# A change to a kernel

A Trainium2 kernel in raw Bass. Each change is traced through the code before it is run; then its result is given, and at the end why.

## The inputs

From the reference program:

~~~python
kernel_name = 'mk_vit_tower_cls_d1_tok_img1024_r4_c0a0ec'
~~~

The reference program's inputs, by name, type and shape:

~~~text
x: float32 [128, 3, 64, 64]
cls_tok: float32 [1, 1, 256]
L0_tok_W: float32 [256, 768]
L0_tok_b: float32 [256]
L0_tok_pos_emb: float32 [16, 256]
L0_attn_wq: float32 [256, 256]
L0_attn_wk_a: float32 [64, 256]
L0_attn_wk_b: float32 [256, 64]
L0_attn_wv_a: float32 [64, 256]
L0_attn_wv_b: float32 [256, 64]
L0_attn_wo: float32 [256, 256]
L0_ffn_Wq: float32 [256, 1024]
L0_ffn_bq: float32 [1024]
L0_ffn_Wk: float32 [256, 1024]
L0_ffn_bk: float32 [1024]
L0_ffn_Wv: float32 [256, 1024]
L0_ffn_bv: float32 [1024]
L0_ffn_Wr: float32 [256, 16]
L0_ffn_br: float32 [16]
L0_ffn_Wo: float32 [256, 256]
L0_ffn_bo: float32 [256]
~~~

## The kernel

This version passes the check below. Parts that the changes do not touch are left out, as marked.

~~~python
from contextlib import ExitStack
import concourse.bass as bass
from concourse import mybir
ALU = mybir.AluOpType
ACT = mybir.ActivationFunctionType
AX_X = mybir.AxisListType.X
F32 = mybir.dt.float32
F16 = mybir.dt.float16
I32 = mybir.dt.int32
P = 128
B = 128
D = 256
KT = D // P
NPATCH = 16
NTOK = NPATCH + 1
PDIM = 768
PKT = PDIM // P
NH1, HD1 = 16, 16
NE, HD2 = 16, 64
NSLOT = 4
EPS = 1e-5
BANK = 512
QROW = 32
IPG = P // QROW
NGRP = B // IPG
CHUNKS = [[0]] + [[4 * c + 1 + i for i in range(4)] for c in range(NPATCH // 4)]
UG = 2
UI = UG * IPG
NU = NGRP // UG
HH = NH1 // 2
ROWH = HH * NTOK
TP = 8
TU = 8
PU = TP * TU
GU = PU // IPG
NV = -(-(B * NSLOT + NE * (TP - 1)) // TP // TU)
NTILE = NV * TU
NPAIR = NTILE * TP
XS, WS = 16.0, 64.0
CONSTS = {}
_at = 0
CST_FIRST = 0
for _name, _n in (("ident", P), ("own_head", HH), ("even", 1), ("odd", 1), ("eps", 1), ("eps_scaled", 1), ("cos", D), ("sin", D),
                  ("before", P), ("one", P), ("tri", NE * NE), ("tile_starts", B // TP), ("pair", NPAIR),
# ... lines 45 to 47 left out
    if _name == "sin":
        CST_FIRST = _at
NCONST = _at
def free(ap, *dims):
    return bass.AP(ap.tensor, ap.offset, [tuple(ap.ap[0])] + [tuple(d) for d in dims])
def flat(ap):
    return ap.rearrange("p a b -> p (a b)")
def build(nc, a, out, pair_rows):
    with ExitStack() as ctx:
        def sb(name, cols, dt=F32):
            return ctx.enter_context(nc.sbuf_tensor(name, [P, cols], dt))
        def sem(name):
            return ctx.enter_context(nc.semaphore(name))
        r1 = sb("r1", 2 * 2 * UI * ROWH + NGRP * D)
        xT = r1[:, 0:4 * PKT * 512].rearrange("p (c k n) -> p c k n", c=4, k=PKT)
        kx = r1[:, 0:4 * UI * ROWH].rearrange("p (u f n) -> p u f n", u=2, f=2)
        v1 = r1[:, 4 * UI * ROWH:].rearrange("p (g d) -> p g d", g=NGRP)
        _half = NTOK * D // 2
        xh = r1[:, 0:_half].bitcast(F16).rearrange("p (n d) -> p n d", n=NTOK)
        xl = r1[:, _half:2 * _half].bitcast(F16).rearrange("p (n d) -> p n d", n=NTOK)
        og = r1[:, 2 * _half:2 * _half + NSLOT * NTOK * HD2].rearrange("p (s n) -> p s n", s=NSLOT)
        og2 = r1[:, 0:NTOK * D].rearrange("p (n d) -> p n d", n=NTOK)
        ogT = r1[:, 4 * _half:4 * _half + 2 * D].rearrange("p (u d) -> p u d", u=2)
        r2 = sb("r2", 6144)
        tokw = r2[:, 0:PKT * D].rearrange("p (k d) -> p k d", k=PKT)
        xn = r2[:, 1536:1536 + 8 * D].rearrange("p (r d) -> p r d", r=8)
        xnT = r2[:, 3584:3584 + 2 * KT * 512].rearrange("p (u k n) -> p u k n", u=2, k=KT)
        wst = r2[:, 0:4 * 1536].rearrange("p (s n) -> p s n", s=4)
        v2 = r2[:, 0:2048].rearrange("p (u g d) -> p u g d", u=2, g=GU)
        o2 = r2[:, 2048:4096].rearrange("p (u g d) -> p u g d", u=2, g=GU)
        p2 = r2[:, 4096:5120].rearrange("p (u g q) -> p u g q", u=2, g=GU)
        p2T = r2[:, 5120:6144].rearrange("p (u g q) -> p u g q", u=2, g=GU)
        r3 = sb("r3", 2 * 2 * B * NTOK + B * QROW)
        qr = r3[:, 0:2 * B * NTOK].rearrange("p (f n) -> p f n", f=2)
        oT = qr
        kr = r3[:, 4352:8704].rearrange("p (f n) -> p f n", f=2)
        lat = r3[:, 8704:8704 + B * QROW]
        p1 = lat[:, 0:2048].rearrange("p (u b q) -> p u b q", u=2, b=32)
        p1T = lat[:, 2048:4096].rearrange("p (u b q) -> p u b q", u=2, b=32)
        xg = r3[:, 0:8192].bitcast(F16).rearrange("p (u k n) -> p u k n", u=2, k=2 * KT)
        q2 = r3[0:HD2, 8192:8192 + 2 * PU * NTOK].rearrange("p (u n) -> p u n", u=2)
        k2 = r3[0:HD2, 10368:10368 + 2 * PU * NTOK].rearrange("p (u n) -> p u n", u=2)
        h = sb("h", NTOK * D)[:, :].rearrange("p (n d) -> p n d", n=NTOK)
        wh = sb("wh", KT * NE * 192, F16)[:, :].rearrange("p (k e d) -> p k e d", k=KT, e=NE)
        wl = sb("wl", KT * NE * 192, F16)[:, :].rearrange("p (k e d) -> p k e d", k=KT, e=NE)
        wb = sb("wb", NE * 192, F16)[:, :].rearrange("p (e d) -> p e d", e=NE)
        ones = sb("ones", max(P, TP * NTOK), F16)
        ident16 = sb("ident16", P, F16)
        pairs_of = sb("pairs_of", NPAIR, F16)
        cst = sb("cst", NCONST)
        wq = sb("wq", KT * 2 * D)[:, :].rearrange("p (k t d) -> p k t d", k=KT, t=2)
        wlat = sb("wlat", KT * P)[:, :].rearrange("p (k d) -> p k d", k=KT)
        wk = sb("wk", 2 * D)[:, :].rearrange("p (t d) -> p t d", t=2)
        wv = sb("wv", D)
        wo1 = sb("wo1", KT * D)[:, :].rearrange("p (k d) -> p k d", k=KT)
        wo2 = sb("wo2", KT * D)[:, :].rearrange("p (k d) -> p k d", k=KT)
        wr = sb("wr", KT * NE)[:, :].rearrange("p (k e) -> p k e", k=KT)
        tokb = sb("tokb", D)
# ... lines 106 to 110 left out
        shift = sb("shift", NTOK)
        xs = sb("xs", 2 * D)[:, :].rearrange("p (u d) -> p u d", u=2)
        mx = sb("mx", 2 * 32)[:, :].rearrange("p (u b) -> p u b", u=2)
        rs = sb("rs", 2 * 32)[:, :].rearrange("p (u b) -> p u b", u=2)
        rinv = sb("rinv", 2 * 32)[:, :].rearrange("p (u b) -> p u b", u=2)
        odd_part = sb("odd_part", 2 * 136)[:, :].rearrange("p (f n) -> p f n", f=2)
        msumT = sb("msumT", KT * P)[:, :].rearrange("p (k n) -> p k n", k=KT)
        rt = r2[:, 2048:3584]
        warm = sb("warm", 1)
        idx = sb("idx", NSLOT, I32)
        heads = sb("heads", NTILE, I32)
        ps = ctx.enter_context(nc.psum_tensor("ps", [P, 8 * BANK], F32))
        def bank(i, lo=0, hi=BANK):
            return ps[:, i * BANK + lo:i * BANK + hi]
        def const(name):
            lo, hi = CONSTS[name]
            return cst[:, lo:hi]
        ident = const("ident")
        ld = {n: sem(f"ld_{n}") for n in
              ("tokw", "x0_0", "x0_1", "x0_2", "x0_3", "x1", "x2", "x3", "cst", "cst_rest", "cls", "pos0", "pos1", "tokb", "wq", "wlat", "wk", "wv",
               "wo1", "wo2", "wr", "bo", "w0", "w1", "w2", "w3", "w4", "w5")}
        ps_clear = sem("ps_clear")
        lat_clear = sem("lat_clear")
        p1_clear = sem("p1_clear")
        hb_ready = sem("hb_ready")
        embedded = sem("embedded")
        h_ready = sem("h_ready")
        st_ready = sem("st_ready")
        mv_ready = sem("mv_ready")
        sd_ready = sem("sd_ready")
        rstd_ready = sem("rstd_ready")
        xn_ready = sem("xn_ready")
        xn_turned = sem("xn_turned")
        xnT_ready = sem("xnT_ready")
        turning = sem("turning")
        rotated = sem("rotated")
        proj_in = sem("proj_in")
        proj_act = sem("proj_act")
        proj_dve = sem("proj_dve")
        lat_in = sem("lat_in")
        lat_ready = sem("lat_ready")
        v_in = sem("v_in")
        v_act = sem("v_act")
        v_dve = sem("v_dve")
# ... lines 155 to 168 left out
        w_low = sem("w_low")
        wo1_done = sem("wo1_done")
        h2_ready = sem("h2_ready")
        st2_ready = sem("st2_ready")
# ... lines 173 to 176 left out
        xs_ready = sem("xs_ready")
        xh_ready = sem("xh_ready")
        xl_ready = sem("xl_ready")
        small = sem("small")
        msum_done = sem("msum_done")
        msum_ready = sem("msum_ready")
        logits_done = sem("logits_done")
        nmax_ready = sem("nmax_ready")
        rexp_done = sem("rexp_done")
        route = sem("route")
        mask_ready = sem("mask_ready")
        ranks_done = sem("ranks_done")
        head_col = sem("head_col")
        head_row = sem("head_row")
        heads_ready = sem("heads_ready")
        pairs_ready = sem("pairs_ready")
        idx_ready = sem("idx_ready")
        hbo_ready = sem("hbo_ready")
        xg_clear = sem("xg_clear")
        p2_clear = sem("p2_clear")
        fill_done = sem("fill_done")
        fill_act = sem("fill_act")
        fill_dve = sem("fill_dve")
        qk_done = sem("qk_done")
        q2_ready = sem("q2_ready")
        k2_ready = sem("k2_ready")
        v2_in = sem("v2_in")
        v2_ready = sem("v2_ready")
        s2_done = sem("s2_done")
        mx2_ready = sem("mx2_ready")
        sub2_done = sem("sub2_done")
        exp2_done = sem("exp2_done")
        rs2_ready = sem("rs2_ready")
        rinv2_ready = sem("rinv2_ready")
        p2T_ready = sem("p2T_ready")
        pv2_done = sem("pv2_done")
        o2_ready = sem("o2_ready")
        o2_stored = [sem(f"o2_stored{i}") for i in range(2)]
        og_ready = [sem(f"og_ready{s}") for s in range(NSLOT)]
        og2_ready = sem("og2_ready")
# ... lines 217 to 221 left out
        def turned_pairs(c):
            return sum(-(-len(x) // 2) for x in CHUNKS[:c + 1])
        NPROJ = 4 * len(CHUNKS)
        HALF_PROJ = NPROJ // 2
        NFILL = 9
        FILL_ACT = [0, 2, 4, 6, 8]
        FILL_DVE = [1, 3, 5, 7]
        QK_ROUNDS = [range(0, 3), range(3, 6), range(6, TU)]
        TCOL = TP * NTOK
        block = ctx.enter_context(nc.Block())
        @block.sync
        def _(sp):
            def load(name, dst, src):
                sp.dma_start(dst, src).then_inc(ld[name], 16)
            load("cls", h[:, 0, :], a["cls"].partition_broadcast(P))
            load("tokw", tokw, a["tokw"])
            def patches(i):
                load(f"x0_{i}", xT[:, 0, :, P * i:P * i + P], a["x"][0, :, :, P * i:P * i + P])
# ... lines 240 to 253 left out
                load(f"x{c}", xT[:, c], a["x"][c])
            load("wv", wv[:, :], a["wv"])
            load("wo1", wo1, a["wo1"])
            load("wo2", wo2, a["wo2"])
            load("wr", wr, a["wr"])
            load("bo", bo[:, :], a["bo"].partition_broadcast(P))
            sp.wait_ge(lat_in, len(CHUNKS))
            sp.wait_ge(proj_in, NPROJ)
            for s in range(4):
                load(f"w{s}", wst[:, s, :], a["w"][s])
            for s in range(2):
                sp.wait_ge(w_low, s + 1)
                load(f"w{4 + s}", wst[:, s, :], a["w"][4 + s])
            for v in range(NV):
                sp.wait_ge(o2_ready, v + 1)
                rows = pair_rows[v * PU:(v + 1) * PU, :].rearrange("(g j) (q d) -> j q g d", j=IPG, q=NTOK)
                for j in range(IPG):
                    sp.dma_start(rows[j, 0:16], o2[QROW * j:QROW * j + 16, v % 2]).then_inc(o2_stored[v % 2], 16)
                for j in range(IPG):
                    sp.dma_start(rows[j, 16:17], o2[QROW * j + 16:QROW * j + 17, v % 2])\
                        .then_inc(o2_stored[v % 2], 16)
            for c in CHUNKS:
                sp.wait_ge(y_ready, c[-1] + 1)
                sp.dma_start(out[:, c[0]:c[-1] + 1, :], h[:, c[0]:c[-1] + 1, :]).then_inc(stored, 16)
            sp.wait_ge(stored, 16 * len(CHUNKS))
        @block.gpsimd
        def _(pool):
            pool.memset(lat, 0.0).then_inc(lat_clear, 1)
            pool.wait_ge(ld["tokb"], 16)
            pool.wait_ge(ld["pos0"], 16)
            def bias(n):
                pool.tensor_tensor(h[:, n, :], h[:, n, :], tokb[:, :], ALU.add).then_inc(hb_ready, 1)
            def rotate(w, i):
                pool.tensor_tensor(w[:, 0, :], w[:, 0, :], const("cos"), ALU.mult).then_inc(turning, 1)
                pool.tensor_tensor(w[:, 1, :], w[:, 1, :], const("sin"), ALU.mult).then_inc(turning, 1)
                pool.wait_ge(turning, 2 * i + 2)
                pool.tensor_tensor(w[:, 0, :], w[:, 0, :], w[:, 1, :], ALU.add).then_inc(rotated, 1)
            for n in CHUNKS[1]:
# ... lines 292 to 301 left out
                    bias(n)
            def expand(u):
                if u >= 2:
                    pool.wait_ge(s_done, u - 1)
                pool.tensor_tensor(
                    free(kx[:, u % 2, 0, :], (ROWH, UI), (NTOK, HH), (1, NTOK)),
                    free(kr[:, 0, UI * NTOK * u:], (NTOK, UI), (0, HH), (1, NTOK)),
                    free(const("own_head"), (0, UI), (1, HH), (0, NTOK)), ALU.mult).then_inc(kx0_ready, 1)
            def normalise(u):
                pool.wait_ge(rinv_ready, u + 1)
                pool.tensor_tensor(p1[:, u % 2, :, 0:NTOK], p1[:, u % 2, :, 0:NTOK],
                                   free(rinv[:, u % 2, :], (1, 32), (0, NTOK)), ALU.mult).then_inc(norm_done, 1)
            pool.wait_ge(proj_act, HALF_PROJ)
            pool.wait_ge(proj_dve, HALF_PROJ)
            pool.wait_ge(embedded, NPATCH)
            expand(0)
            expand(1)
            pool.wait_ge(v_in, NGRP // 4)
            pool.memset(p1, 0.0).then_inc(p1_clear, 1)
            for u in range(NU):
                if u + 2 < NU:
                    expand(u + 2)
                normalise(u)
            pool.wait_ge(wo1_done, NTOK)
            pool.memset(xg, 0.0).then_inc(xg_clear, 1)
            pool.memset(p2, 0.0).then_inc(p2_clear, 1)
            pool.wait_ge(ld["bo"], 16)
            pool.wait_ge(xs_ready, NTOK)
            for n in range(NTOK):
                pool.tensor_tensor(h[:, n, :], h[:, n, :], bo[:, :], ALU.add).then_inc(hbo_ready, 1)
            for i in range(2):
                pool.wait_ge(o2_stored[i], len(range(i, NV, 2)) * 8 * 16)
            pool.wait_ge(idx_ready, 1)
            for s in range(NSLOT):
                pool.indirect_dma_start(og[:, s, :], None, pair_rows,
                                        bass.IndirectOffsetOnAxis(ap=idx[:, s:s + 1], axis=0))\
                    .then_inc(og_ready[s], 16)
        @block.scalar
        def _(act):
            def turned(c, k):
                i = (turned_pairs(c - 1) if c else 0) + k
                act.wait_ge(xn_turned, i + 1)
                if c >= 2:
                    act.wait_ge(proj_in, 4 * (c - 2) + 2)
                    act.wait_ge(lat_in, c - 1)
                n = min(2, len(CHUNKS[c]) - 2 * k) * P
                nc.scalar.activation(free(xnT[:, c % 2, 0, 2 * P * k:], (512, KT), (1, n)),
                                     free(bank(2 + k), (256, KT), (1, n)), ACT.Copy).then_inc(xnT_ready, 1)
            def project_out(r):
                act.wait_ge(proj_in, r + 1)
                chunk = CHUNKS[r // 4]
                nc.scalar.activation(free((qr if r % 4 < 2 else kr)[:, r % 2, chunk[0]:], (1, len(chunk)), (NTOK, B)),
                                     free(bank(4 + r % 4), (P, len(chunk)), (1, P)), ACT.Copy).then_inc(proj_act, 1)
            act.wait_ge(ld["cst"], 16)
            act.wait_ge(lat_clear, 1)
            def deviation(n):
                act.wait_ge(mv_ready, n + 1)
                nc.scalar.activation(sd[:, n:n + 1], mv[:, n, 1:2], ACT.Sqrt, bias=const("eps")).then_inc(sd_ready, 1)
            def latents_out(c):
                chunk = CHUNKS[c]
                act.wait_ge(lat_in, c + 1)
                for g in range(UG):
                    nc.scalar.activation(
                        free(lat[:, chunk[0] + P * g:], (1, len(chunk)), (QROW * UI, NU), (QROW, IPG)),
                        free(bank(2, g), (P, len(chunk)), (UI, NU), (UG, IPG)), ACT.Copy).then_inc(lat_ready, 1)
            deviation(0)
            for c in range(1, len(CHUNKS) + 1):
# ... lines 369 to 382 left out
            def v1_out(r):
                act.wait_ge(v_in, r + 1)
                nc.scalar.activation(free(v1[:, 2 * r, :], (1, BANK)), bank(4 + r % 4), ACT.Copy).then_inc(v_act, 1)
            def expand(u):
                if u >= 2:
                    act.wait_ge(s_done, u - 1)
                for e in range(HH):
                    lo = CONSTS["own_head"][0] + e
                    nc.scalar.activation(free(kx[:, u % 2, 1, e * NTOK:], (ROWH, UI), (1, NTOK)),
                                         free(kr[:, 1, UI * NTOK * u:], (NTOK, UI), (1, NTOK)), ACT.Copy,
                                         scale=cst[:, lo:lo + 1]).then_inc(kx1_ready, 1)
# ... lines 394 to 403 left out
            def odd_heads(u):
                act.wait_ge(pv_done, IPG * (u + 1))
                if u >= 1:
                    act.wait_ge(oT_ready, 2 * u)
                nc.scalar.activation(free(odd_part[:, 0, :], (136, 2), (NTOK, UI), (1, NTOK)),
                                     free(bank(4 + 2 * (u % 2), NTOK), (2 * NTOK, 2), (P, UI), (1, NTOK)),
                                     ACT.Copy, scale=const("odd")).then_inc(odd_ready, 1)
            def split_high(s):
                act.wait_ge(ld[f"w{s}"], 16)
                dst = free(wh[:, s // 2, NE // 2 * (s % 2), :] if s < 4 else wb[:, NE // 2 * (s - 4), :], (1, 1536))
                nc.scalar.activation(dst, wst[:, s % 4, :], ACT.Copy, scale=WS).then_inc(w_high, 1)
            for i in range(NU + 3):
                if i < NU:
                    act.wait_ge(sub_done, i + 1)
                    nc.scalar.activation(p1[:, i % 2, :, 0:NTOK], p1[:, i % 2, :, 0:NTOK], ACT.Exp,
                                         scale=HD1 ** -0.5).then_inc(exp_done, 1)
                if i >= 3:
# ... lines 421 to 429 left out
            for i in range(NTOK + 1):
                if i < NTOK:
                    at = NTOK + i
                    act.wait_ge(mv2_ready, i + 1)
                    nc.scalar.activation(sd[:, at:at + 1], mv[:, at, 1:2], ACT.Sqrt, bias=const("eps_scaled"),
                                         scale=XS ** -2).then_inc(sd2_ready, 1)
                if i >= 1:
                    n = i - 1
                    at = NTOK + n
                    act.wait_ge(shift_ready, n + 1)
                    if n >= 2:
                        act.wait_ge(xl_ready, n - 1)
                    nc.scalar.activation(xs[:, n % 2, :], h[:, n, :], ACT.Identity, bias=shift[:, n:n + 1],
                                         scale=rstd[:, at:at + 1]).then_inc(xs_ready, 1)
                    act.wait_ge(xs_ready, n + 1)
                    nc.scalar.activation(xh[:, n, :], xs[:, n % 2, :], ACT.Copy).then_inc(xh_ready, 1)
            nc.scalar.activation(warm[:, :], const("eps"), ACT.Exp).then_inc(small, 1)
            act.wait_ge(nmax_ready, 1)
            nc.scalar.activation(rt[:, 32:48], rt[:, 0:16], ACT.Exp, bias=rt[:, 16:17],
                                 accum_out=rt[:, 17:18]).then_inc(rexp_done, 1)
            act.wait_ge(xg_clear, 1)
            def fill_out(v, f):
                at = NFILL * v + f
                act.wait_ge(fill_done, at + 1)
                if v >= 2 and f == 0:
                    act.wait_ge(v2_in, 2 * (v - 1))
                    act.wait_ge(qk_done, 3 * (v - 1))
                if f < 8:
                    dst = free(xg[:, v % 2, f // 2, 8 * (f % 2):], (QROW, PU), (1, 8))
                    src = free(bank(at % 2), (1, PU), (PU, 8))
                else:
                    dst = free(xg[:, v % 2, 0, NPATCH:], (PU * QROW, 4), (QROW, PU))
                    src = free(bank(at % 2), (PU, 4), (1, PU))
                nc.scalar.activation(dst, src, ACT.Copy).then_inc(fill_act, 1)
            def q_out(v, r):
                act.wait_ge(qk_done, 3 * v + r + 1)
                if v >= 2:
                    act.wait_ge(s2_done, v - 1)
                lo, n = QK_ROUNDS[r][0] * TCOL, TCOL * len(QK_ROUNDS[r])
                nc.scalar.activation(q2[:, v % 2, lo:lo + n], bank(2 + (3 * v + r) % 2, 0, n)[0:HD2], ACT.Copy,
                                     scale=1 / (XS * WS)).then_inc(q2_ready, 1)
            def v_out(v, f):
                act.wait_ge(v2_in, 2 * v + f + 1)
                if v >= 2:
                    act.wait_ge(pv2_done, IPG * (v - 1))
                nc.scalar.activation(free(v2[:, v % 2, 8 * f, :], (1, BANK)), bank(4), ACT.Copy,
                                     scale=1 / (XS * WS)).then_inc(v2_ready, 1)
            for f in FILL_ACT:
                fill_out(0, f)
            for v in range(NV):
                def next_fill(f):
                    if v + 1 < NV:
                        fill_out(v + 1, f)
                q_out(v, 0)
# ... lines 484 to 489 left out
                act.wait_ge(sub2_done, v + 1)
                nc.scalar.activation(p2[:, v % 2, :, 0:NTOK], p2[:, v % 2, :, 0:NTOK], ACT.Exp,
                                     scale=HD2 ** -0.5).then_inc(exp2_done, 1)
                next_fill(6)
# ... lines 494 to 501 left out
        def _(dve):
            dve.memset(ps[:, 0:4 * BANK], 0.0).then_inc(ps_clear, 1)
            dve.memset(ones[:, :], XS).then_inc(small, 1)
            def norm_stats(n):
                if n:
                    dve.wait_ge(embedded, n)
                    dve.wait_ge(hb_ready, n)
                    dve.tensor_tensor(h[:, n, :], bank((n - 1) % 2, 0, D), h[:, n, :], ALU.add).then_inc(h_ready, 1)
                    dve.wait_ge(h_ready, n)
                dve.bn_stats(stats[:, n, :], h[:, n, :]).then_inc(st_ready, 1)
                dve.wait_ge(st_ready, n + 1)
                dve.bn_aggr(mv[:, n, :], stats[:, n, :]).then_inc(mv_ready, 1)
            def norm_out(n):
                dve.wait_ge(sd_ready, n + 1)
                dve.reciprocal(rstd[:, n:n + 1], sd[:, n:n + 1]).then_inc(rstd_ready, 1)
                dve.wait_ge(rstd_ready, n + 1)
                if n >= 8:
                    c = (n - 8 + 3) // 4
                    dve.wait_ge(xn_turned, turned_pairs(c))
                dve.tensor_scalar(xn[:, n % 8, :], h[:, n, :], mv[:, n, 0:1], rstd[:, n:n + 1],
                                  ALU.subtract, ALU.mult).then_inc(xn_ready, 1)
            def project_out(r):
                dve.wait_ge(proj_in, r + 1)
                chunk = CHUNKS[r // 4]
                dve.tensor_copy(free((qr if r % 4 < 2 else kr)[:, r % 2, chunk[0]:], (1, len(chunk)), (NTOK, B)),
                                free(bank(4 + r % 4), (P, len(chunk)), (1, P))).then_inc(proj_dve, 1)
# ... lines 528 to 543 left out
            def v_out(r):
                dve.wait_ge(v_in, r + 1)
                dve.tensor_copy(free(v1[:, 2 * r, :], (1, BANK)), bank(4 + r % 4)).then_inc(v_dve, 1)
            for r in range(1, 8, 2):
                v_out(r)
            def scores(u):
                return free(bank(2 * (u % 2)), (BANK, 2), (NTOK, 16), (1, NTOK))
            def split_low(s):
                dve.wait_ge(w_high, s + 1)
                if s < 4:
                    dst = free(wl[:, s // 2, NE // 2 * (s % 2), :], (1, 1536))
                    high = free(wh[:, s // 2, NE // 2 * (s % 2), :], (1, 1536))
                    src = wst[:, s % 4, :]
                else:
                    dst = high = free(wb[QROW:2 * QROW, NE // 2 * (s - 4), :], (1, 1536))
                    src = wst[QROW:2 * QROW, s % 4, :]
                dve.scalar_tensor_tensor(out=dst, in0=src, scalar=WS, in1=high, op0=ALU.mult, op1=ALU.subtract)\
                    .then_inc(w_low, 1)
            def soft_in(u):
                dve.wait_ge(s_done, u + 1)
                dve.tensor_reduce(mx[:, u % 2, :], scores(u), AX_X, ALU.max).then_inc(mx_ready, 1)
                dve.wait_ge(mx_ready, u + 1)
                if u >= 2:
                    dve.wait_ge(p1T_ready, u - 1)
                dve.tensor_tensor(free(p1[:, u % 2], (512, 2), (32, 16), (1, NTOK)), scores(u),
                                  free(mx[:, u % 2, :], (16, 2), (1, 16), (0, NTOK)),
                                  ALU.subtract).then_inc(sub_done, 1)
            dve.wait_ge(p1_clear, 1)
            for i in range(NU + 3):
                if 2 <= i < NU + 2:
                    u = i - 2
                    dve.wait_ge(norm_done, u + 1)
                    if u >= 2:
                        dve.wait_ge(pv_done, IPG * (u - 1))
                    dve.transpose(free(p1T[:, u % 2], (1, 1024)), free(p1[:, u % 2], (1, 1024)))\
                        .then_inc(p1T_ready, 1)
                if i < NU:
                    soft_in(i)
                if i == 0:
                    v_out(9)
                    v_out(11)
                if 1 <= i < NU + 1:
                    u = i - 1
                    dve.wait_ge(exp_done, u + 1)
                    dve.tensor_reduce(rs[:, u % 2, :], p1[:, u % 2, :, 0:NTOK], AX_X, ALU.add).then_inc(rs_ready, 1)
                    dve.wait_ge(rs_ready, u + 1)
                    if u >= 2:
                        dve.wait_ge(norm_done, u - 1)
                    dve.reciprocal(rinv[:, u % 2, :], rs[:, u % 2, :]).then_inc(rinv_ready, 1)
                if i == 1:
                    v_out(13)
                    v_out(15)
                    dve.wait_ge(v_in, NGRP // 2)
                if i >= 3:
                    u = i - 3
# ... lines 599 to 608 left out
            def residual(n):
                dve.wait_ge(wo1_done, n + 1)
                dve.tensor_tensor(h[:, n, :], bank(n % 4, 0, D), h[:, n, :], ALU.add).then_inc(h2_ready, 1)
            def moments(n):
                dve.wait_ge(h2_ready, n + 1)
                dve.bn_stats(stats[:, NTOK + n, :], h[:, n, :]).then_inc(st2_ready, 1)
            def spread(n):
                dve.wait_ge(st2_ready, n + 1)
                dve.bn_aggr(mv[:, NTOK + n, :], stats[:, NTOK + n, :]).then_inc(mv2_ready, 1)
            def scale(n):
                dve.wait_ge(sd2_ready, n + 1)
                dve.reciprocal(rstd[:, NTOK + n:NTOK + n + 1], sd[:, NTOK + n:NTOK + n + 1]).then_inc(rstd2_ready, 1)
            def shift_of(n):
                dve.wait_ge(rstd2_ready, n + 1)
                dve.scalar_tensor_tensor(out=shift[:, n:n + 1], in0=mv[:, NTOK + n, 0:1], scalar=-1.0,
                                         in1=rstd[:, NTOK + n:NTOK + n + 1], op0=ALU.mult, op1=ALU.mult)\
                    .then_inc(shift_ready, 1)
            def low_half(n):
                dve.wait_ge(xh_ready, n + 1)
                dve.tensor_tensor(xl[:, n, :], xs[:, n % 2, :], xh[:, n, :], ALU.subtract).then_inc(xl_ready, 1)
            for n in range(NTOK + 2):
                if n < NTOK:
                    residual(n)
                if 1 <= n <= NTOK:
                    scale(n - 1)
                if n < NTOK:
                    moments(n)
                if 1 <= n <= NTOK:
                    shift_of(n - 1)
                if n < NTOK:
                    spread(n)
                if n >= 2:
                    low_half(n - 2)
            steps = [0]
            def step(ins):
                steps[0] += 1
                ins.then_inc(route, 1)
                dve.wait_ge(route, steps[0])
            logits, nmax, total, ex = rt[:, 0:16], rt[:, 16:17], rt[:, 17:18], rt[:, 32:48]
            dist, chosen, slot, count = rt[:, 48:64], rt[:, 64:80], rt[:, 80:96], rt[:, 96:112]
            tiles, base, place, end = rt[:, 112:128], rt[:, 128:144], rt[:, 144:160], rt[:, 160:176]
            rank, inv, head, at_slot = rt[:, 176:192], rt[:, 192:193], rt[:, 193:194], rt[:, 196:200]
            in_head, passed = rt[:, 200:216], rt[:, 216:232]
            starts = rt[:, 256:768]
            sq1, sq2, sl = rt[:, 256:512], rt[:, 512:768], rt[:, 768:832]
            hot = rt[:, 832:832 + NPAIR]
            own = ((1, NE), (0, NE))
            other = ((0, NE), (1, NE))
            square = ((NE, NE), (1, NE))
            tri = free(const("tri"), *square)
# ... lines 659 to 702 left out
            def one_hot(lo, hi):
                for s in range(NSLOT):
                    if s == 0:
                        step(dve.tensor_scalar(hot[:, lo:hi], const("pair")[:, lo:hi], at_slot[:, 0:1], None,
                                               ALU.is_equal))
                    else:
                        last = s == NSLOT - 1
                        ins = dve.scalar_tensor_tensor(
                            out=pairs_of[:, lo:hi] if last else hot[:, lo:hi], in0=const("pair")[:, lo:hi],
                            scalar=at_slot[:, s:s + 1], in1=hot[:, lo:hi], op0=ALU.is_equal, op1=ALU.add)
                        if last:
                            ins.then_inc(pairs_ready, 1)
                        else:
                            step(ins)
            one_hot(0, 2 * PU)
            dve.wait_ge(head_row, 1)
            dve.tensor_copy(heads[0:1, :], bank(7, 64, 64 + NTILE)[0:1]).then_inc(heads_ready, 1)
            dve.wait_ge(xg_clear, 1)
            dve.wait_ge(p2_clear, 1)
            def fill_out(v, f):
                at = NFILL * v + f
                dve.wait_ge(fill_done, at + 1)
                if v >= 2 and f == 1:
                    dve.wait_ge(v2_in, 2 * (v - 1))
                    dve.wait_ge(qk_done, 3 * (v - 1))
                dve.tensor_copy(free(xg[:, v % 2, f // 2, 8 * (f % 2):], (QROW, PU), (1, 8)),
                                free(bank(at % 2), (1, PU), (PU, 8))).then_inc(fill_dve, 1)
            def k_out(v, r):
                dve.wait_ge(qk_done, 3 * v + r + 1)
                if v >= 2:
                    dve.wait_ge(s2_done, v - 1)
                lo, n = QK_ROUNDS[r][0] * TCOL, TCOL * len(QK_ROUNDS[r])
                dve.tensor_scalar(k2[:, v % 2, lo:lo + n], bank(2 + (3 * v + r) % 2, 0, n)[HD2:P], 1 / (XS * WS),
                                  None, ALU.mult).then_inc(k2_ready, 1)
            def scores2():
                return free(bank(5), (NTOK, GU), (1, NTOK))
            def soft_in(v):
                dve.wait_ge(s2_done, v + 1)
                dve.tensor_reduce(mx[:, v % 2, 0:GU], scores2(), AX_X, ALU.max).then_inc(mx2_ready, 1)
                dve.wait_ge(mx2_ready, v + 1)
                if v >= 2:
                    dve.wait_ge(p2T_ready, v - 1)
                dve.tensor_tensor(p2[:, v % 2, :, 0:NTOK], scores2(), free(mx[:, v % 2, :], (1, GU), (0, NTOK)),
                                  ALU.subtract).then_inc(sub2_done, 1)
            def soft_out(v):
                dve.wait_ge(exp2_done, v + 1)
                if v >= 2:
                    dve.wait_ge(pv2_done, IPG * (v - 1))
                dve.transpose(free(p2T[:, v % 2], (1, 512)), free(p2[:, v % 2], (1, 512))).then_inc(p2T_ready, 1)
                dve.tensor_reduce(rs[:, v % 2, 0:GU], p2[:, v % 2, :, 0:NTOK], AX_X, ALU.add).then_inc(rs2_ready, 1)
                dve.wait_ge(rs2_ready, v + 1)
                if v >= 2:
                    dve.wait_ge(o2_ready, v - 1)
                dve.reciprocal(rinv[:, v % 2, 0:GU], rs[:, v % 2, 0:GU]).then_inc(rinv2_ready, 1)
            def head_out(v):
                dve.wait_ge(pv2_done, IPG * (v + 1))
                dve.wait_ge(rinv2_ready, v + 1)
                if v >= 2:
                    dve.wait_ge(o2_stored[v % 2], v // 2 * 8 * 16)
                dve.tensor_tensor(o2[:, v % 2], free(bank(6), (HD2, GU), (1, HD2)),
                                  free(rinv[:, v % 2, :], (1, GU), (0, HD2)), ALU.mult).then_inc(o2_ready, 1)
            for f in FILL_DVE:
                fill_out(0, f)
            for v in range(NV):
                def next_fill(f):
                    if v + 1 < NV:
                        fill_out(v + 1, f)
                k_out(v, 0)
                k_out(v, 1)
                next_fill(1)
                k_out(v, 2)
                if v == 0:
                    one_hot(2 * PU, NPAIR)
                next_fill(3)
                soft_in(v)
                next_fill(5)
                soft_out(v)
                next_fill(7)
                if v >= 1:
                    head_out(v - 1)
            head_out(NV - 1)
            for s in range(NSLOT):
                dve.wait_ge(og_ready[s], 16)
# ... lines 786 to 792 left out
        def _(pe):
            def embed(n):
                c, i = divmod(n - 1, 4)
                pe.wait_ge(ld[f"x{c}" if c else f"x0_{i}"], 16)
                if n > 2:
                    pe.wait_ge(h_ready, n - 2)
                for k in range(PKT):
                    mm = pe.matmul(bank((n - 1) % 2, 0, D), xT[:, c, k, i * P:(i + 1) * P], tokw[:, k, :],
                                   start=k == 0, stop=k == PKT - 1)
                mm.then_inc(embedded, 1)
            def turn(c, k):
                pe.wait_ge(xn_ready, CHUNKS[c][min(2 * k + 1, len(CHUNKS[c]) - 1)] + 1)
                if c >= 1 and k == 0:
                    pe.wait_ge(lat_ready, UG * c)
                if c >= 2 and k == 1:
                    pe.wait_ge(xnT_ready, turned_pairs(c - 1))
                for i, n in enumerate(CHUNKS[c][2 * k:2 * k + 2]):
                    for t in range(KT):
                        mm = pe.transpose(bank(2 + k, 256 * t + P * i, 256 * t + P * i + P),
                                          xn[:, n % 8, P * t:P * t + P], ident)
                mm.then_inc(xn_turned, 1)
            def project(r, moving, weights, kts):
                if r >= 4:
                    pe.wait_ge(proj_dve if r % 2 else proj_act, (r - 4) // 2 + 1)
                n = P * len(CHUNKS[r // 4])
                for k in range(kts):
                    mm = pe.matmul(bank(4 + r % 4, 0, n), weights(k)[:, P * (r % 2):P * (r % 2) + P], moving(k),
                                   start=k == 0, stop=k == kts - 1)
                mm.then_inc(proj_in, 1)
# ... lines 822 to 834 left out
            def keys(c):
                if c == 0:
                    pe.wait_ge(rotated, 3)
                pe.wait_ge(lat_ready, UG * (c + 1))
                latents = lambda k: free(lat[:, CHUNKS[c][0]:], (1, len(CHUNKS[c])), (QROW, B))
                project(4 * c + 2, latents, lambda k: wk[:, 0, :], 1)
                project(4 * c + 3, latents, lambda k: wk[:, 0, :], 1)
# ... lines 842 to 859 left out
            def scores(u):
                pe.wait_ge(kx0_ready, u + 1)
                pe.wait_ge(kx1_ready, HH * (u + 1))
                if u >= 2:
                    pe.wait_ge(sub_done, u - 1)
                for f in range(2):
                    for i in range(UI):
                        j, at = QROW * (i % IPG), i // IPG * ROWH
                        img = UI * u + UG * (i % IPG) + i // IPG
                        mm = pe.matmul(bank(2 * (u % 2) + f, at, at + ROWH)[j:j + NTOK],
                                       qr[:, f, NTOK * img:NTOK * img + NTOK],
                                       kx[:, u % 2, f, ROWH * i:ROWH * i + ROWH], start=True, stop=True)
                mm.then_inc(s_done, 1)
            def weigh(u):
# ... lines 874 to 876 left out
                for turn, j in enumerate((0, 2, 1, 3)):
                    rows = slice(QROW * j, QROW * j + NTOK)
                    if turn >= 2:
                        pe.wait_ge(pv_done, IPG * u + turn - 1)
                    for g in range(UG):
                        for f in range(2):
                            at = 2 * P * (j % 2) + P * g + 2 * NTOK * f
                            for c in range(4):
                                b = 16 * f + HH * g + 2 * c
                                lo = P * f + QROW * c
                                mm = pe.matmul(bank(4 + 2 * (u % 2) + j // 2, at, at + 2 * NTOK)[QROW * c:QROW * c + QROW],
                                               v1[rows, UG * u + g, lo:lo + QROW],
                                               p1T[rows, u % 2, b:b + 2, 0:NTOK], start=True, stop=True)
                    mm.then_inc(pv_done, 1)
            pe.wait_ge(ld["wv"], 16)
            for r in range(NGRP // 2):
                if r == 8:
                    scores(0)
# ... lines 895 to 900 left out
                for i in range(2):
                    g = 2 * r + i
                    mm = pe.matmul(bank(4 + r % 4, D * i, D * i + D), lat[:, P * g:P * g + P], wv[:, :],
                                   start=True, stop=True)
                mm.then_inc(v_in, 1)
            pe.wait_ge(v_act, NGRP // 4)
            pe.wait_ge(v_dve, NGRP // 4)
            for u in range(NU):
                if u + 2 < NU:
# ... lines 910 to 914 left out
            def sum_tokens(n):
                pe.wait_ge(xl_ready, n + 1)
                for k in range(KT):
                    for x in (xh, xl):
                        mm = pe.matmul(bank(4 + k, 0, P), x[:, n, P * k:P * k + P], ident16[:, :],
                                       start=n == 0 and x is xh, stop=n == NTOK - 1 and x is xl)
                return mm
            for n in range(NTOK + 3):
                if n < NTOK:
                    if n >= 4:
                        pe.wait_ge(h2_ready, n - 3)
                    for k in range(KT):
                        mm = pe.matmul(bank(n % 4, 0, D), free(oT[:, k, n:], (NTOK, B)), wo1[:, k, :],
                                       start=k == 0, stop=k == KT - 1)
                    mm.then_inc(wo1_done, 1)
                if n >= 3:
                    mm = sum_tokens(n - 3)
# ... lines 932 to 944 left out
            def gather(v, f):
# ... lines 946 to 956 left out
                for i, (k, n) in enumerate(jobs):
                    x = (xh, xl)[k // KT]
                    lo = P * (k % KT)
                    mm = pe.matmul(bank(at % 2, PU * i, PU * i + PU), x[:, n, lo:lo + P],
                                   pairs_of[:, PU * v:PU * v + PU], start=True, stop=True)
                mm.then_inc(fill_done, 1)
            def gathered(v):
                pe.wait_ge(fill_act, len(FILL_ACT) * (v + 1))
                pe.wait_ge(fill_dve, len(FILL_DVE) * (v + 1))
            TERMS = [(k, w, x) for k in range(KT) for w, x in ((wh, 0), (wl, 0), (wh, 1))]
            def qk(v, r, head):
                at = 3 * v + r
                if at >= 2:
                    pe.wait_ge(q2_ready, at - 1)
                    pe.wait_ge(k2_ready, at - 1)
                for i, t in enumerate(QK_ROUNDS[r]):
                    dst = bank(2 + at % 2, TCOL * i, TCOL * i + TCOL)
                    for m, (k, w, x) in enumerate(TERMS):
                        pe.matmul(dst, flat(w[:, k, bass.ds(head[t], 1), 0:P]),
                                  free(xg[:, v % 2, KT * x + k, TP * QROW * t:], (QROW, TP), (1, NTOK)),
                                  start=m == 0, stop=False)
                    mm = pe.matmul(dst, flat(wb[:, bass.ds(head[t], 1), 0:P]), ones[:, 0:TCOL], start=False, stop=True)
                mm.then_inc(qk_done, 1)
            def v_of(v, f, head):
                at = 2 * v + f
                if at >= 1:
                    pe.wait_ge(v2_ready, at)
                for i in range(8):
                    g = 8 * f + i
                    e = head[g * IPG // TP]
                    dst = bank(4, HD2 * i, HD2 * i + HD2)
                    for m, (k, w, x) in enumerate(TERMS):
                        pe.matmul(dst, xg[:, v % 2, KT * x + k, P * g:P * g + P],
                                  flat(w[:, k, bass.ds(e, 1), P:]), start=m == 0, stop=False)
                    mm = pe.matmul(dst, ones[:, 0:P], flat(wb[:, bass.ds(e, 1), P:]), start=False, stop=True)
                mm.then_inc(v2_in, 1)
            def scores2(v):
                pe.wait_ge(q2_ready, 3 * (v + 1))
                pe.wait_ge(k2_ready, 3 * (v + 1))
                if v >= 1:
                    pe.wait_ge(sub2_done, v)
                for p in range(PU):
                    j, at = QROW * (p % IPG), p // IPG * NTOK
                    mm = pe.matmul(bank(5, at, at + NTOK)[j:j + NTOK], q2[:, v % 2, NTOK * p:NTOK * p + NTOK],
                                   k2[:, v % 2, NTOK * p:NTOK * p + NTOK], start=True, stop=True)
                mm.then_inc(s2_done, 1)
            def weigh2(v, j):
                pe.wait_ge(p2T_ready, v + 1)
                pe.wait_ge(v2_ready, 2 * (v + 1))
                if v >= 1:
                    pe.wait_ge(o2_ready, v)
                rows = slice(QROW * j, QROW * j + NTOK)
                for g in range(GU):
                    mm = pe.matmul(bank(6 + g // 8, g % 8 * HD2, g % 8 * HD2 + HD2)[rows],
                                   p2T[rows, v % 2, g, 0:NTOK], v2[rows, v % 2, g, :], start=True, stop=True)
                mm.then_inc(pv2_done, 1)
            pe.wait_ge(w_low, 6)
# ... lines 1014 to 1016 left out
            def heads_of(v):
                _, head = nc.values_load_multi_w_load_instructions(
                    heads[0:1, TU * v:TU * v + TU], engines=(mybir.EngineType.PE,), min_val=0, max_val=NE - 1,
                    skip_runtime_bounds_check_because="a count of heads, and no more than NE - 1")
                return head
            pe.wait_ge(heads_ready, 1)
            for v in range(NV):
                head = heads_of(v)
                gathered(v)
                def next_fill(f):
                    if v + 1 < NV:
                        gather(v + 1, f)
                def last_weigh(j):
                    if v >= 1:
                        weigh2(v - 1, j)
# ... lines 1032 to 1046 left out
                last_weigh(3)
            for j in range(IPG):
                weigh2(NV - 1, j)
            pe.wait_ge(ld["wo2"], 16)
            pe.wait_ge(og2_ready, NSLOT)
# ... lines 1052 to 1070 left out
    def put(name, value):
        lo, hi = CONSTS[name]
        tab[:, lo:hi] = value
# ... lines 1074 to 1093 left out
def kernel(**inputs):
# ... lines 1095 to 1099 left out
    def tiled(w):
        return np.ascontiguousarray(w.reshape(-1, P, w.shape[1]).transpose(1, 0, 2))
    rows = np.concatenate([np.arange(D), np.arange(D) ^ 1])
    image = i["x"].reshape(B, 3, 4, 16, 4, 16).transpose(2, 1, 3, 5, 4, 0).reshape(4, PKT, P, 512)
    wk = np.zeros((P, 2 * D), np.float32)
    wk[:64] = i["L0_attn_wk_b"][rows].T
    wv = np.zeros((P, D), np.float32)
    wv[64:] = i["L0_attn_wv_b"].T
# ... lines 1108 to 1111 left out
    wb = np.zeros((2, P, NE // 2 * 192), np.float32)
    wb[:, 0] = wb[:, QROW] = bias.reshape(2, NE // 2 * 192)
    arrays = {
        "x": np.ascontiguousarray(image.transpose(0, 2, 1, 3)),
# ... lines 1116 to 1119 left out
        "cst": constants(np, i["L0_ffn_br"]),
        "wq": tiled(i["L0_attn_wq"][rows].T).reshape(P, KT, 2, D),
        "wlat": tiled(np.concatenate([i["L0_attn_wk_a"], i["L0_attn_wv_a"]]).T),
        "wk": wk.reshape(P, 2, D),
# ... lines 1124 to 1131 left out
    aps = {n: nc.dram_tensor(f"in_{n}", v.shape, mb.dt.from_np(v.dtype), kind="ExternalInput").ap()
           for n, v in arrays.items()}
    out = nc.dram_tensor("out", (B, NTOK, D), F32, kind="ExternalOutput").ap()
    pair_rows = nc.dram_tensor("pair_rows", (NPAIR, NTOK * HD2), F32, kind="Internal").ap()
# ... lines 1136 to 1139 left out
~~~

## The check

Each version is built for the chip and then run in the instruction-level simulator with its race detector on. The run must end, and the outputs must be finite and agree with the reference within bounds. A version can fail by a data race, a semaphore race, a deadlock, NaN or inf, wrong values, a read of memory that it has not written, or a refusal by the build. The simulator fills memory that was never written with NaN and refuses most reads of bytes that still belong to an earlier tile.

## Change 1, to the kernel above

~~~diff
--- before.py
+++ after.py
@@ -131,7 +131,6 @@
                "wo1", "wo2", "wr", "bo", "w0", "w1", "w2", "w3", "w4", "w5")}
         ps_clear = sem("ps_clear")
         lat_clear = sem("lat_clear")
-        p1_clear = sem("p1_clear")
         hb_ready = sem("hb_ready")
         embedded = sem("embedded")
         h_ready = sem("h_ready")
@@ -192,8 +191,6 @@
         pairs_ready = sem("pairs_ready")
         idx_ready = sem("idx_ready")
         hbo_ready = sem("hbo_ready")
-        xg_clear = sem("xg_clear")
-        p2_clear = sem("p2_clear")
         fill_done = sem("fill_done")
         fill_act = sem("fill_act")
         fill_dve = sem("fill_dve")
@@ -268,10 +265,7 @@
                 sp.wait_ge(o2_ready, v + 1)
                 rows = pair_rows[v * PU:(v + 1) * PU, :].rearrange("(g j) (q d) -> j q g d", j=IPG, q=NTOK)
                 for j in range(IPG):
-                    sp.dma_start(rows[j, 0:16], o2[QROW * j:QROW * j + 16, v % 2]).then_inc(o2_stored[v % 2], 16)
-                for j in range(IPG):
-                    sp.dma_start(rows[j, 16:17], o2[QROW * j + 16:QROW * j + 17, v % 2])\
-                        .then_inc(o2_stored[v % 2], 16)
+                    sp.dma_start(rows[j], o2[QROW * j:QROW * j + NTOK, v % 2]).then_inc(o2_stored[v % 2], 16)
             for c in CHUNKS:
                 sp.wait_ge(y_ready, c[-1] + 1)
                 sp.dma_start(out[:, c[0]:c[-1] + 1, :], h[:, c[0]:c[-1] + 1, :]).then_inc(stored, 16)
@@ -316,21 +310,21 @@
             pool.wait_ge(embedded, NPATCH)
             expand(0)
             expand(1)
-            pool.wait_ge(v_in, NGRP // 4)
-            pool.memset(p1, 0.0).then_inc(p1_clear, 1)
             for u in range(NU):
                 if u + 2 < NU:
                     expand(u + 2)
                 normalise(u)
-            pool.wait_ge(wo1_done, NTOK)
-            pool.memset(xg, 0.0).then_inc(xg_clear, 1)
-            pool.memset(p2, 0.0).then_inc(p2_clear, 1)
+            def low_half(n):
+                pool.wait_ge(xh_ready, n + 1)
+                pool.tensor_tensor(xl[:, n, :], xs[:, n % 2, :], xh[:, n, :], ALU.subtract).then_inc(xl_ready, 1)
+            for n in range(NTOK):
+                low_half(n)
             pool.wait_ge(ld["bo"], 16)
             pool.wait_ge(xs_ready, NTOK)
             for n in range(NTOK):
                 pool.tensor_tensor(h[:, n, :], h[:, n, :], bo[:, :], ALU.add).then_inc(hbo_ready, 1)
             for i in range(2):
-                pool.wait_ge(o2_stored[i], len(range(i, NV, 2)) * 8 * 16)
+                pool.wait_ge(o2_stored[i], len(range(i, NV, 2)) * IPG * 16)
             pool.wait_ge(idx_ready, 1)
             for s in range(NSLOT):
                 pool.indirect_dma_start(og[:, s, :], None, pair_rows,
@@ -447,7 +441,7 @@
             act.wait_ge(nmax_ready, 1)
             nc.scalar.activation(rt[:, 32:48], rt[:, 0:16], ACT.Exp, bias=rt[:, 16:17],
                                  accum_out=rt[:, 17:18]).then_inc(rexp_done, 1)
-            act.wait_ge(xg_clear, 1)
+            act.wait_ge(wo1_done, NTOK)
             def fill_out(v, f):
                 at = NFILL * v + f
                 act.wait_ge(fill_done, at + 1)
@@ -568,7 +562,7 @@
                 dve.tensor_tensor(free(p1[:, u % 2], (512, 2), (32, 16), (1, NTOK)), scores(u),
                                   free(mx[:, u % 2, :], (16, 2), (1, 16), (0, NTOK)),
                                   ALU.subtract).then_inc(sub_done, 1)
-            dve.wait_ge(p1_clear, 1)
+            dve.wait_ge(v_in, NGRP // 4)
             for i in range(NU + 3):
                 if 2 <= i < NU + 2:
                     u = i - 2
@@ -623,10 +617,7 @@
                 dve.scalar_tensor_tensor(out=shift[:, n:n + 1], in0=mv[:, NTOK + n, 0:1], scalar=-1.0,
                                          in1=rstd[:, NTOK + n:NTOK + n + 1], op0=ALU.mult, op1=ALU.mult)\
                     .then_inc(shift_ready, 1)
-            def low_half(n):
-                dve.wait_ge(xh_ready, n + 1)
-                dve.tensor_tensor(xl[:, n, :], xs[:, n % 2, :], xh[:, n, :], ALU.subtract).then_inc(xl_ready, 1)
-            for n in range(NTOK + 2):
+            for n in range(NTOK + 1):
                 if n < NTOK:
                     residual(n)
                 if 1 <= n <= NTOK:
@@ -637,8 +628,6 @@
                     shift_of(n - 1)
                 if n < NTOK:
                     spread(n)
-                if n >= 2:
-                    low_half(n - 2)
             steps = [0]
             def step(ins):
                 steps[0] += 1
@@ -717,8 +706,6 @@
             one_hot(0, 2 * PU)
             dve.wait_ge(head_row, 1)
             dve.tensor_copy(heads[0:1, :], bank(7, 64, 64 + NTILE)[0:1]).then_inc(heads_ready, 1)
-            dve.wait_ge(xg_clear, 1)
-            dve.wait_ge(p2_clear, 1)
             def fill_out(v, f):
                 at = NFILL * v + f
                 dve.wait_ge(fill_done, at + 1)
@@ -758,7 +745,7 @@
                 dve.wait_ge(pv2_done, IPG * (v + 1))
                 dve.wait_ge(rinv2_ready, v + 1)
                 if v >= 2:
-                    dve.wait_ge(o2_stored[v % 2], v // 2 * 8 * 16)
+                    dve.wait_ge(o2_stored[v % 2], v // 2 * IPG * 16)
                 dve.tensor_tensor(o2[:, v % 2], free(bank(6), (HD2, GU), (1, HD2)),
                                   free(rinv[:, v % 2, :], (1, GU), (0, HD2)), ALU.mult).then_inc(o2_ready, 1)
             for f in FILL_DVE:
~~~

### Trace

1. The diff, in order.
- Semaphores `p1_clear`, `xg_clear`, `p2_clear` go.
- SP: the two stores per `j` (16 rows, 1 row) become one of 17 rows from `o2`, on `o2_stored[v % 2]`.
- Pool: memsets of `p1`, `xg`, `p2` go with the waits `v_in >= 8` and `wo1_done >= 17`. `low_half` (`xs`, `xh`, `xl`) arrives. The `o2_stored` totals use `IPG`.
- Act: `xg_clear` becomes `wo1_done >= NTOK`.
- DVE: `p1_clear` becomes `v_in >= NGRP // 4`. `low_half` goes and the loop shortens to `NTOK + 1`. The waits on `xg_clear` and `p2_clear` go. `head_out` counts by `IPG`.

2. Stores. `rows[j]` has q, g, d = 17, 16, 64, and the source `o2[32j:32j+17, v % 2]` has 17 partitions of 16 by 64. The shapes agree. Each v adds 4·16 = 64 to its semaphore. At v = 2 `head_out` waits for 1·64, the total of v = 0. At v = 3 it waits for 64 on the other semaphore, and at v = 4 for 128. The next stores on a semaphore cannot be issued before `o2_ready` of that v, so the count cannot be met by a later DMA. Pool's final total is the number of slot uses times 64. The Trainium skill page on DMA says that only the full 16 per DMA means the data landed; these waits take full totals. This closes.

3. `low_half` on Pool: operands are SBUF, fp32 minus fp16 into fp16, so no PSUM operand. For n = 0 Pool waits `xh_ready >= 1`; Act increments that after `xs_ready >= 1`. Act writes `xs[:, 0]` again at n = 2 after `xl_ready >= 1`, which is the end of Pool's read of slot 0. At n = 16 it waits for 15. Does this form a cycle? Act's `xs` needs `shift_ready` from DVE, and DVE's loop waits only on PE, Act and itself. Pool's loop waits only on Act. PE's own wait on `xl_ready` is in `sum_tokens(n - 3)`, which comes after the output projection of token n, so there is no cycle. The last trip of DVE is n = 17, with `scale(16)` and `shift_of(16)`; `residual`, `moments` and `spread` stop at 16. All 17 shifts are produced.

4. Does `xl` overwrite live `kx`? `_half` = 2176, and `kx` covers columns 0..4351 of `r1`, so `xl` lies on its upper half. `xh_ready` follows `shift_ready`, which follows `h2_ready` and `wo1_done`. PE issues the output projection after all scores, and the skill's PSUM page states that matmuls complete in program order. The old reads are over.

5. `p1` without its memset. The first act of Pool is `pool.memset(lat, 0.0)` over all 4096 columns. `latents_out` writes at stride `QROW` the token columns `chunk[0] + ...`, that is 0..16 of every 32. `p1 = lat[:, 0:2048]` has the same 32-column blocks, so columns 17..31 are zero still. `soft_in` writes 0..16 of all partitions. The DVE transpose then reads written bytes only, all finite. The pad rows of scores come from PSUM banks 0..3, memset at the start. Closed by the first memset.

6. Is `p1` free at `v_in >= 8`? The first 2048 columns are groups 0..15, read by r = 0..7 as `lat[:, P * g:P * g + P]`. The eighth increment ends r = 7, and the `keys` reads of `lat` that precede are on the same PE queue. `p1T` starts at column 2048; its first write is at i = 2, after `dve.wait_ge(v_in, NGRP // 2)` at i = 1. The chain lat_clear, Act, `lat_ready`, PE, `v_in`, DVE orders the memset before the transpose. No race here.

7. `xg` ordering. It covers columns 0..8191 of `r3`, which are `qr`/`oT` and most of `kr`. Act waits `wo1_done >= 17`; DVE has waited for it in `residual(16)`. The reads of `kr` by both `expand` functions precede the scores by `kx0_ready` and `kx1_ready`. The fills do not race with them.

8. Who writes the pad columns of `xg` now? `fill_out` with f = 0..7 writes `xg[:, v % 2, f // 2, 8 * (f % 2):]` with dims `(QROW, PU), (1, 8)`, tokens 0..15. f = 8 writes token 16 for four k. Columns 17..31 of each 32 have no writer as fp16. They keep the bits of fp32 `oT` and `kr`. These bytes were written (4352 columns each), so it is not a read of unwritten memory.

9. Who reads them? `qk` reads `(QROW, TP), (1, NTOK)`, columns 0..16 only. `v_of` reads `xg[:, v % 2, KT * x + k, P * g:P * g + P]`, all 128 columns, so the pads enter as stationary data. For v = 0, f = 0, i = 0 columns 17..31 are fp16 views of fp32 words. The high half of a moderate fp32 has top exponent bits that are not all ones, so it is finite. The low half is mantissa bits 15..0, and its fp16 exponent is bits 14..10; for projection or attention sums of fp32 these are close to random, all ones once in 32. That pattern is fp16 inf or NaN. Over 128 partitions and seven or eight low-half pads per 32, several are met in the first matmul.

10. Where do they go? Output row m depends only on stationary column m, so rows 17..31 of each quadrant of bank 4 become inf or NaN. `v_out` copies the full bank into `v2`, all partitions. `weigh2` reads `v2[rows]` with rows 32j..32j+16, so the final output does not take them. The non-finite values do appear as operands of the `v_of` matmul, its result, and `v2`. The check counts NaN or inf on the way as a failure.

11. `p2` without its memset. Columns 4096..5119 of `r2` hold `wst` slots 2 and 3, finite fp32 weights, fully loaded. The transpose moves columns 17..31 into pad rows of `p2T`, and `weigh2` reads 17 rows and `0:NTOK`. Act's reads of `wst` end before `w_high`, on which DVE's `split_low` waits. Finite and ordered.

12. Weighing. Stores, counts, `low_half` and `p1` hold, and no race or cycle was found. The fault is the pads of `xg`: fp32 remains read as fp16 in `v_of` at v = 0, independent of schedule. The outputs would be right in value, since no used row depends on them; whether the run ends there rests on intermediates being held to finiteness. The forecast is a non-finite value on the way, met first in `v_of`.

Verdict before the run: it produces NaN or inf (chance of passing: 30 in 100).

### Result

The version produced NaN or inf.

~~~text
NonfiniteError: r3 has 85 nan elements, 0.518798828125%
~~~

## Trying a fix

Steps 9 and 10 found this fault. 85 of 16384 is the printed 0.518798828125%, and 16384 is 128 by 128: one stationary `xg` read of `v_of`, in `r3`. The repair must supply finite pad columns 17..31 before that read, behind the last use of `oT`.

~~~diff
--- before.py
+++ after.py
@@ -192,4 +192,5 @@
         idx_ready = sem("idx_ready")
         hbo_ready = sem("hbo_ready")
+        xg_clear = sem("xg_clear")
         fill_done = sem("fill_done")
         fill_act = sem("fill_act")
@@ -320,4 +321,6 @@
             for n in range(NTOK):
                 low_half(n)
+            pool.wait_ge(wo1_done, NTOK)
+            pool.memset(xg, 0.0).then_inc(xg_clear, 1)
             pool.wait_ge(ld["bo"], 16)
             pool.wait_ge(xs_ready, NTOK)
@@ -442,5 +445,5 @@
             nc.scalar.activation(rt[:, 32:48], rt[:, 0:16], ACT.Exp, bias=rt[:, 16:17],
                                  accum_out=rt[:, 17:18]).then_inc(rexp_done, 1)
-            act.wait_ge(wo1_done, NTOK)
+            act.wait_ge(xg_clear, 1)
             def fill_out(v, f):
                 at = NFILL * v + f
@@ -707,4 +710,5 @@
             dve.wait_ge(head_row, 1)
             dve.tensor_copy(heads[0:1, :], bank(7, 64, 64 + NTILE)[0:1]).then_inc(heads_ready, 1)
+            dve.wait_ge(xg_clear, 1)
             def fill_out(v, f):
                 at = NFILL * v + f
~~~

The memset zeroes all of `xg`, and both fill engines wait for it, so the pads stay zero. It stands after Pool's `low_half` loop: before it, the wait for `wo1_done` would likely close a cycle through `sum_tokens` and `xl_ready`. Act gives every `xh_ready` before it waits on `xg_clear`, so no cycle appears. The `p1` and `p2` memsets stay out, since their pads are finite. A race in later stages that the NaN hid is the main risk, and a small one. Chance of passing: 89 in 100.

The patched version passed the check.

The run confirms that zeroed pads end the fault; it was not on a chip. `memset`, `xg_clear` and both waits were tested only together. The pads again hold zeros, so the non-finite operands are gone; no used row depended on them before or after. It gives up one of the three dropped memsets and the fills' freedom from Pool's memset. Clearing only the pads, with PE waiting before `v_of`, is another place to mend. `pool.wait_ge(wo1_done, NTOK)` adds no order: `xh_ready >= 17` already implies it.

## Why change 1 failed

For matmuls like those of `v_of`, an operand is read whole, so its pads need finite bytes under the reader's own dtype even when no used row depends on them. The rule comes from the checker, which refuses non-finite operands. Before the change, `pool.memset(xg, 0.0)` gave those bytes, and both fill engines waited for it on `xg_clear`.

On a chip, likely only the checker objects: a bad stationary column reaches only its own output row, `weigh2` takes rows 32j to 32j+16 of `v2`, and each `v_of` group starts with `start=m == 0`. Not run on a chip.

The trace in hindsight. The forecast was right. Steps 8 and 9 decided it.

Step 9 leaves one count open: "seven or eight low-half pads per 32". Column 17 is odd, a high half, so the low halves are exactly seven and the high halves eight. Step 10 overreaches in saying that rows 17..31 of each quadrant of bank 4 become inf or NaN: output row m depends only on stationary column m, and by step 9 the odd columns are high halves and finite, so only the even rows 18, 20, ..., 30 can.

The doubt left in step 12, whether finiteness of intermediates ends the run, is settled by the message. That `p1` and `p2` do without their memsets, that the stores merge and that `low_half` runs on Pool are supported by the patched version, which keeps all of these. The near-random low mantissa bits were an estimate. Seven columns in each of four strips over 128 partitions are 3584 elements, and one in 32 of them is 112, so the count seen is of that order.

To carry over. When a clear of a padded buffer is removed, find every read wider than the fills and ask what bits lie in the pads under the reader's dtype: finite fp32 remains viewed as fp16 can be NaN, and this checker stops on them even where the results are discarded.
